# A change to a kernel

A Trainium2 kernel in raw Bass. Each change is traced through the code before it is run; then its result is given, and at the end why.

## The inputs

From the reference program:

~~~python
kernel_name = 'mk_seq_postln_d1_jaxref_r8_9094c1'
~~~

The reference program's inputs, by name, type and shape:

~~~text
L0_attn_x: float32 [2, 512, 512]
L0_attn_in_proj_w: float32 [18560, 512]
L0_attn_conv_w: float32 [10240, 1, 4]
L0_attn_conv_b: float32 [10240]
L0_attn_dt_bias: float32 [128]
L0_attn_A_log: float32 [128]
L0_attn_D: float32 [128]
L0_attn_norm_w: float32 [8192]
L0_attn_out_proj_w: float32 [512, 8192]
L0_ffn_lora_A: float32 [8, 16, 512]
L0_ffn_lora_B: float32 [8, 512, 16]
L0_ffn_W: float32 [512, 512]
L0_ffn_bias: float32 [512]
L0_ffn_lora_weights: float32 [8]
~~~

## The kernel

This version passes the check below. Parts that the changes do not touch are left out, as marked.

~~~python
import concourse.bass as bass
from concourse import mybir
from contextlib import ExitStack
F32 = mybir.dt.float32
F32R = mybir.dt.float32r
ALU = mybir.AluOpType
ACT = mybir.ActivationFunctionType
AX = mybir.AxisListType
P = 128
BATCH, SEQ, HID = 2, 512, 512
TOK = BATCH * SEQ
KC = HID // P
HEADS, HD, NST, GROUPS, TAPS = 128, 64, 128, 8, 4
INTER = HEADS * HD
CHUNKS = TOK // P
CPB = CHUNKS // BATCH
UNITS = 2 * GROUPS
UH = HEADS // UNITS
UT = UH * HD // P
GW = INTER // GROUPS
EPS = 1e-5
TILE_GATE, TILE_HS, TILE_B, TILE_C, TILE_DT = 0, INTER // P, 2 * INTER // P, 2 * INTER // P + GROUPS, 2 * INTER // P + 2 * GROUPS
WORK = [
# ... lines 24 to 29 left out
FIRST = [("DT", 0, (0, 1)), ("B", 0, (0, 1)), ("G0", 0, (0,)), ("C", 0, (0, 1)), ("G0", 1, (0,)), ("H", 0, (0, 1)),
         ("H", 1, (0, 1)), ("H", 2, (0, 1)), ("H", 3, (0, 1)), ("G0", 2, (0,)), ("G0", 3, (0,))]
class Tile:
    def __init__(self, kind, j, batches, n, item, e):
        self.kind, self.j, self.batches, self.n, self.item, self.e = kind, j, batches, n, item, e
def _tiles(work, e):
# ... lines 36 to 39 left out
    return out, n, item
_pro, PRE_TILES, PRE_ITEMS = _tiles([(1, 7, w) for w in FIRST], 1)
PROLOGUE = [t for _, _, t in _pro]
_all, GRP_TILES, GRP_ITEMS = _tiles([(e, c, w) for e in range(2) for c in range(8) for w in WORK[e][c]], 0)
STEP_TILES = [[[t for te, tc, t in _all if (te, tc) == (e, c)] for c in range(8)] for e in range(2)]
LOOP_TILES = [t for _, _, t in _all]
BANKS = 3
assert PRE_ITEMS % BANKS == 0 and GRP_ITEMS % BANKS == 0 and GRP_TILES % 2 == 0
WO_LOADS = {STEP_TILES[0][4][0].n: (0, 1, (0, 1, 2, 3)), STEP_TILES[1][4][0].n: (1, 0, (0, 1)), 2: (0, 0, (2, 3))}
def wait(eng, sem, value):
    if not (isinstance(value, int) and value <= 0):
        eng.wait_ge(sem, value)
def bcast(ap, at, n):
    dims = [list(d) for d in ap.ap]
    return bass.AP(tensor=ap.tensor, offset=ap.offset, ap=dims[:at] + [[0, n]] + dims[at:])
def mixer_ffn_kernel(nc, x_t, x_tok, w_t, unit_chan, group_chan, dt_bias, a_log, wo_t,
                     ffn_w, lora_a, lora_b, lora_w, ffn_bias, eye, upper, out):
    ctx = ExitStack()
    with ctx:
        def sb(name, shape, dt=F32):
            return ctx.enter_context(nc.sbuf_tensor(name, shape, dt))
        def sem(name):
            return ctx.enter_context(nc.semaphore(name))
        def pair(name):
            return [sem(f"{name}{i}") for i in range(2)]
        acum_d = nc.dram_tensor("acum_d", (CHUNKS, HEADS, P), F32, kind="Internal").ap()
        eacum_d = nc.dram_tensor("eacum_d", (CHUNKS, 2, HEADS // 2, P), F32, kind="Internal").ap()
        elast_d = nc.dram_tensor("elast_d", (HEADS, CHUNKS), F32, kind="Internal").ap()
        tok_d = nc.dram_tensor("tok_d", (P, UNITS, 3 * CHUNKS * UH), F32, kind="Internal").ap()
# ... lines 69 to 113 left out
        proj = [ctx.enter_context(nc.psum_tensor(f"proj{i}", [P, SEQ], F32)) for i in range(BANKS)]
        p_hid = ctx.enter_context(nc.psum_tensor("p_hid", [P, UH, HD], F32))
        p_yd = ctx.enter_context(nc.psum_tensor("p_yd", [P, UT, P], F32))
        p_st = ctx.enter_context(nc.psum_tensor("p_st", [P, 512], F32))
        p_out = ctx.enter_context(nc.psum_tensor("p_out", [P, HID], F32))
        p_misc = ctx.enter_context(nc.psum_tensor("p_misc", [P, 512], F32))
# ... lines 120 to 123 left out
        x_hi_ready, x_lo_ready = sem("x_hi_ready"), sem("x_lo_ready")
        w_hi_ready, w_lo_ready = sem("w_hi_ready"), sem("w_lo_ready")
        wo_hi_ready, wo_lo_ready = sem("wo_hi_ready"), sem("wo_lo_ready")
        proj_ready = sem("proj_ready")
# ... lines 128 to 162 left out
        G = GROUPS - 1
        FFN_BANK = lambda t: proj[1 + t % 2][:]
        block = ctx.enter_context(nc.Block())
        def step(g, e, c):
            return g * 16 + (8 * e + c)
        def carried(g, e, c):
            return g * 12 + (6 * e + 3 * (c // CPB) + c % CPB)
        def updates(g, e, c):
            return g * 12 + (6 * e + 3 * (c // CPB) + min(c % CPB + 1, 3))
        def bslot(c):
            return c - c // CPB
        def decays(g, e, c):
            return g * 8 + (4 * e + 2 * (c // CPB) + min(c % CPB, 2))
        def after(e, c):
            return (0, e, c + 1) if c < 7 else ((0, 1, 0) if e == 0 else (1, 0, 0))
        def ahead(e, c, n):
            k = 8 * e + c + n
            return k // 16, k % 16 // 8, k % 8
        def dslot(c):
            return 0 if c % 2 else 1 + c // 2 % 2
        def decay_round(g, e, c):
            return 8 * g + (4 * e + c // 2 + 1) if c % 2 else 4 * g + (2 * e + c // 4 + 1)
        def tile_n(g, t):
            return t.n if g is None else g * GRP_TILES + (PRE_TILES + t.n)
        def item_n(g, t, i):
            return t.item + i if g is None else g * GRP_ITEMS + (PRE_ITEMS + t.item + i)
        def bank(t, i):
            return (t.item + i) % BANKS
        def bank_use(g, t, i):
            k = (t.item + i) // BANKS + 1
            return k if g is None else g * (GRP_ITEMS // BANKS) + (PRE_ITEMS // BANKS + k)
        def conv_n(g, t, i):
            if g is None:
                return sum(2 for s in PROLOGUE if s.kind in "BCH" and s.n < t.n) + i + 1
            before = sum(2 for s in LOOP_TILES if s.kind in "BCH" and s.n < t.n)
            return g * (2 * (2 * UT + 2)) + (2 * (UT + 2) + before + i + 1)
        def unit_of(g, t):
# ... lines 200 to 202 left out
        def uslot_of(t):
            return t.e if t.kind == "G1" else 1 - t.e
        def wslot(g, t):
            return (t.n if g is None else PRE_TILES + t.n) % 2
        def tiles_of(e, c, last):
            return [t for t in STEP_TILES[e][c] if not (last and e == 1 and t.kind != "G1")]
        def split_after(e, c, i, last):
            n = STEP_TILES[e][c][i].n + 2
            off, t = divmod(n, GRP_TILES)
            t = LOOP_TILES[t]
            if last and (off or (t.e == 1 and t.kind != "G1")):
                return None
            return off, t
        def groups(body):
            for g in range(GROUPS):
                body(g, g == GROUPS - 1)
        def raw_round(g, t):
            return t.n // 2 + 1 if g is None else g * (GRP_TILES // 2) + ((PRE_TILES + t.n) // 2 + 1)
        def wo_src(j):
            return wo_raw[:, j, :] if j < 2 else c_new[:, (j - 2) * HID:(j - 1) * HID]
# ... lines 223 to 226 left out
        def free_w(eng, g, t):
            seq = PROLOGUE if g is None else LOOP_TILES
            k = t.n - 2
            if k >= 0:
                eng.wait_ge(proj_ready, item_n(g, seq[k], len(seq[k].batches) - 1) + 1)
            elif g is not None:
# ... lines 233 to 235 left out
                else:
                    p = LOOP_TILES[k]
                    eng.wait_ge(proj_ready, item_n(g - 1, p, len(p.batches) - 1) + 1)
        def load_unit(q, u, slot):
# ... lines 240 to 246 left out
        def load_channels(q, u, slot):
            q.dma_start(uch[:, slot, :], unit_chan[bass.ds(u, 1)].rearrange("o p n -> p (o n)")).then_inc(unit_loaded[slot], 16)
# ... lines 249 to 264 left out
        def _(sp):
            def load_w(g, t):
                n = tile_n(g, t) - 1
                if g is None and t.n < 2:
                    n = 0
                wait(sp, w_hi_ready, n)
                wait(sp, w_lo_ready, n)
                sp.dma_start(raw[:, wslot(g, t), :], w_src(g, t)).then_inc(raw_loaded[wslot(g, t)], 16)
            def load_wo(g, e, j):
# ... lines 274 to 307 left out
            for j in range(2, UT):
                load_wo(0, 0, j)
            load_w(0, LOOP_TILES[0])
            sp.wait_ge(tok_laid, 4)
            sp.wait_ge(dt_laid, 1)
            sp.dma_start(tok_d.rearrange("p u n -> p (u n)"),
                         tok_all.rearrange("p u q c h -> p (u q c h)")).then_inc(toks_stored, 16)
            load_w(0, LOOP_TILES[1])
            def load_tile(g, t, last):
                if last and t.e == 1 and t.kind != "G1":
                    return
                load_w(g, t)
                if t.n in WO_LOADS:
                    off, we, js = WO_LOADS[t.n]
                    if not (last and off) and (g + off, we) != (0, 0):
                        for j in js:
                            load_wo(g + off, we, j)
            load_tile(0, LOOP_TILES[2], False)
            load_tile(0, LOOP_TILES[3], False)
            sp.wait_ge(toks_stored, 16)
            sp.wait_ge(tok_here, 1)
            sp.dma_start(acc[:], x_tok).then_inc(acc_loaded, 16)
            def body(g, last):
                for e in range(2):
                    for c in range(8):
                        o1, e1, c1 = ahead(e, c, 1)
                        if c1 % CPB and not (last and o1):
                            load_eac(sp, g + o1, e1, c1)
                        od, ed, cd = ahead(e, c, 2 if c % 2 else 4)
                        if not (last and od):
                            load_decay(sp, g + od, ed, cd)
                        for t in tiles_of(e, c, last):
                            off, n = divmod(t.n + 4, GRP_TILES)
                            if not (last and off):
                                load_tile(g + off, LOOP_TILES[n], last)
                        if c == 7 and not last:
                            load_channels(sp, 2 * g + (e + 2), e)
                            load_unit(sp, 2 * g + (e + 2), e)
                        if e == 0 and c == 4 and not last:
                            load_group(sp, g + 1)
                        if last and (e, c) == (0, 7):
                            for dst, src in ((ffn_w_sb, ffn_w), (lora_a_sb, lora_a), (lora_b_sb, lora_b),
                                             (bias_sb, bass.AP(tensor=ffn_bias.tensor, offset=0, ap=[[0, P], [1, HID]])),
                                             (lw[:], lora_w)):
                                sp.dma_start(dst, src).then_inc(ffn_loaded, 16)
# ... lines 353 to 361 left out
        def _(pe):
            def project(g, t):
                n = tile_n(g, t)
                ws = wslot(g, t)
                pe.wait_ge(w_hi_ready, n + 1)
                pe.wait_ge(w_lo_ready, n + 1)
                for i, b in enumerate(t.batches):
                    dst = proj[bank(t, i)]
                    wait(pe, proj_free[bank(t, i)], bank_use(g, t, i) - 1)
                    cols = slice(b * SEQ, (b + 1) * SEQ)
                    for k in range(KC):
                        if t.kind == "DT":
                            pe.wait_ge(x_lo_ready, KC * i + k + 1)
                        nc.tensor.matmul(dst[:], w_hi[:, ws, k, :], x_hi[:, k, cols], start=(k == 0), stop=False)
                        nc.tensor.matmul(dst[:], w_hi[:, ws, k, :], x_lo[:, k, cols], start=False, stop=False)
                        mm = nc.tensor.matmul(dst[:], w_lo[:, ws, k, :], x_hi[:, k, cols], start=False, stop=(k == KC - 1))
                    mm.then_inc(proj_ready, 1)
            def front(g, e, c):
                u = 2 * g + e
                wait(pe, xdt_ready, step(g, e, c))
                if c == 0 or c == CPB:
                    pe.wait_ge(hs_ready, 8 * u + (8 if c else 7 if u else 4))
                for j in range(UT):
                    mm = nc.tensor.transpose(p_hid[:, 2 * j:2 * j + 2, :].rearrange("p a b -> p (a b)"),
                                             hs[:, e, j, c * P:(c + 1) * P], ident[:])
                mm.then_inc(hid_ready, 1)
                if e == 0:
                    if c % CPB == 0:
                        pe.wait_ge(b_ready, 2 * g + 2)
                        pe.wait_ge(c_ready, 2 * g + 2)
                    wait(pe, cb_taken, 8 * g + c)
                    wait(pe, var_taken, 8 * g - 2 + min(c, 2))
                    cols = slice(c * P, (c + 1) * P)
                    mm = nc.tensor.matmul(p_misc[:, 0:P], bT[:, cols], cT[:, cols], start=True, stop=True)
                    if c % CPB != CPB - 1:
                        mm = nc.tensor.transpose(p_misc[:, P:2 * P], bT[:, cols], ident[:])
                    mm.then_inc(cb_ready, 1)
# ... lines 399 to 426 left out
                mm.then_inc(yoff_ready, 1)
            def norm_sum(g, c, last):
                pe.wait_ge(sqs_ready, step(g, 1, c) + 1)
                pe.wait_ge(cb_taken, 8 * g + (8 if c < 6 or last else c + 3))
                wait(pe, var_taken, 8 * g + c)
                if last:
                    nc.tensor.matmul(p_misc[:, 2 * P:2 * P + 1], sqs[:, c, :], ones[:], start=True, stop=False)
                mm = nc.tensor.matmul(p_misc[:, 2 * P:2 * P + 1], last_sqs(c) if last else sqs[:, c, :], ones[:], start=not last, stop=True)
                mm.then_inc(var_ready, 1)
            def to_tokens(n, src):
                banks = [p_hid[:].rearrange("p a b -> p (a b)"), p_yd[:].rearrange("p a b -> p (a b)")]
                for h in range(2):
                    if n == 2:
                        pe.wait_ge(dt_turned, h + 1)
                    else:
                        wait(pe, tok_laid, n + h - 3)
                    for i in range(4):
                        mm = nc.tensor.transpose(banks[h][:, i * P:(i + 1) * P], src[:, (4 * h + i) * P:(4 * h + i + 1) * P], ident[:])
                    mm.then_inc(pe_pre, 1)
            def fold_lora(k):
                if k == 0:
                    pe.wait_ge(ffn_loaded, 80)
                    pe.wait_ge(coef_ready, 1)
                    for tile in LOOP_TILES:
                        if tile.kind == "G1" and tile.e == 1:
                            pe.wait_ge(proj_free[bank(tile, 0)], bank_use(G, tile, 0))
                wait(pe, w_folded, k - 1)
                nc.tensor.matmul(FFN_BANK(k), lora_a_sb[:, k * P:(k + 1) * P], lora_b_sb, start=True, stop=False)
                nc.tensor.matmul(FFN_BANK(k)[:, k * P:(k + 1) * P], ident[:], ident[:], start=False, stop=True).then_inc(lora_ready, 1)
            def turn(t):
                pe.wait_ge(centred, t + 1)
                wait(pe, yt_copied, t)
                for k in range(KC):
                    mm = nc.tensor.transpose(proj[0][:, k * P:(k + 1) * P], acc[:, t, k * P:(k + 1) * P], ident[:])
                mm.then_inc(ln_turned, 1)
            def ffn(t):
                pe.wait_ge(w_folded, KC)
                wait(pe, ffn_sum, t - 1)
                pe.wait_ge(yt_copied, t + 1)
                for k in range(KC):
                    mm = nc.tensor.matmul(FFN_BANK(t), yT(t)[:, k, :], ffn_w_sb[:, k, :], start=(k == 0), stop=(k == KC - 1))
                mm.then_inc(ffn_out, 1)
            def running_sums():
                for h, psum in enumerate((p_st, p_out)):
                    pe.wait_ge(dt_turned, h + 1)
                    for i in range(4):
                        c = 4 * h + i
                        mm = nc.tensor.matmul(psum[:, i * P:(i + 1) * P], sc[1][:, c * P:(c + 1) * P], tri[:], start=True, stop=True)
                    mm.then_inc(summed, 1)
            for t in PROLOGUE[:4]:
                project(None, t)
            pe.wait_ge(cst_loaded, 64)
            pe.wait_ge(dve_pre, 5)
            to_tokens(0, sc[0])
            project(None, PROLOGUE[4])
            running_sums()
            project(None, PROLOGUE[5])
            pe.wait_ge(scanned, 2)
            to_tokens(2, sc[2])
            project(None, PROLOGUE[6])
            pe.wait_ge(act_pre, 5)
            to_tokens(4, sc[4])
            for t in PROLOGUE[7:10]:
                project(None, t)
            pe.wait_ge(tok_laid, 4)
            pe.wait_ge(pool_pre, 1)
            front(0, 0, 0)
            project(None, PROLOGUE[10])
            def body(g, last):
                for e in range(2):
                    for c in range(8):
                        s = step(g, e, c)
                        todo = list(tiles_of(e, c, last))
                        ffn_step = last and e == 1
                        if c % CPB and not (ffn_step and c > 1):
                            carried_out(g, e, c)
                        if todo:
                            project(g, todo.pop(0))
                        if e == 1 and c > 1:
                            norm_sum(g, c - 2, last)
                        elif e == 0 and c < 2 and not (g == 0):
                            norm_sum(g - 1, 6 + c, False)
                        pe.wait_ge(xdt_ready, s + 1)
                        pe.wait_ge(mix_ready, s + 1)
                        wait(pe, y_ready, s)
                        for h in range(UH):
                            mm = nc.tensor.matmul(p_yd[(h % 2) * HD:(h % 2 + 1) * HD, h // 2, :],
                                                  xdt[:, h, :], decay[:, dslot(c), h, :], start=True, stop=True)
                        mm.then_inc(yd_ready, 1)
                        off, ne, ncn = after(e, c)
                        if not (last and off):
                            front(g + off, ne, ncn)
                        if c % CPB != CPB - 1:
                            pe.wait_ge(xd_ready, updates(g, e, c))
                            wait(pe, yoff_scaled, carried(g, e, c))
                            xh, xl = xd_hi[:].rearrange("p a b -> p (a b)"), xd_lo[:].rearrange("p a b -> p (a b)")
                            nc.tensor.matmul(p_st[:], b_hi[:, bslot(c), :], xh, start=True, stop=False)
                            nc.tensor.matmul(p_st[:], b_hi[:, bslot(c), :], xl, start=False, stop=False)
                            nc.tensor.matmul(p_st[:], b_lo[:, bslot(c), :], xh, start=False, stop=True).then_inc(st_ready, 1)
                        if ffn_step and c >= 4:
                            ffn(c - 4)
                        if ffn_step and c in (4, 5, 6):
                            carried_out(g, e, c + 1)
                        if ffn_step and c >= 3:
                            turn(c - 3)
                        if c == 1:
                            for t in todo:
                                project(g, t)
                            todo = []
                            if ffn_step:
                                carried_out(g, e, 2)
                        if c:
                            project_out(g, e, c - 1)
                            if last and (e, c) == (1, 7):
                                norm_sum(g, 6, True)
                        elif e:
                            project_out(g, 0, 7)
                        elif not (g == 0):
                            project_out(g - 1, 1, 7)
                        for t in todo:
                            project(g, t)
                        if ffn_step and c == 2:
                            carried_out(g, e, 3)
                            fold_lora(0)
                            fold_lora(1)
                        if ffn_step and c == 3:
                            fold_lora(2)
                            fold_lora(3)
# ... lines 555 to 565 left out
        def _(act):
            def split_hi(g, t):
                s = wslot(g, t)
                act.wait_ge(raw_loaded[s], 16 * raw_round(g, t))
                free_w(act, g, t)
                nc.scalar.activation(w_hi[:, s].rearrange("p a b -> p (a b)"), raw[:, s, :], ACT.Copy).then_inc(w_hi_ready, 1)
            def drain_proj(g, t, items=(0, 1)):
                for i, b in enumerate(t.batches):
                    if i not in items:
                        continue
                    act.wait_ge(proj_ready, item_n(g, t, i) + 1)
                    src = proj[bank(t, i)][:]
                    u, us = unit_of(g, t), uslot_of(t)
                    cols = slice(b * SEQ, (b + 1) * SEQ)
                    if t.kind in ("G0", "G1"):
                        wait(act, gated, 8 * u if t.kind == "G1" else 8 * u - 4)
                        nc.scalar.activation(gate[:, b, t.j, :], src, ACT.Silu).then_inc(proj_free[bank(t, i)], 1)
                        continue
                    if t.kind == "H":
                        wait(act, gated, 8 * u - 8)
                        dst, w, bias = hs[:, us, t.j, cols], conv_w(us, t.j, 3), conv_w(us, t.j, 4)
                        act.wait_ge(unit_loaded[us], chan_count(g, t))
                    else:
                        k = "BC".index(t.kind)
                        if t.kind == "C":
                            wait(act, c_ready, 0 if g is None else 2 * g + 2)
                            wait(act, wo_lo_ready, 0 if g is None else (2 * g + 2) * UT)
                        dst, w, bias = (bT, c_new)[k][:, cols], gch[:, k, 3:4], gch[:, k, 4:5]
                        act.wait_ge(group_loaded, 16 if g is None else 16 * g + 32)
                    nc.scalar.activation(dst, src, ACT.Identity, scale=w, bias=bias).then_inc(tap3_done, 1)
            def silus(g, tiles, items=(0, 1)):
                for t in tiles:
                    for i, b in enumerate(t.batches):
                        if i not in items:
                            continue
                        cols = slice(b * SEQ, (b + 1) * SEQ)
                        act.wait_ge(proj_free[bank(t, i)], bank_use(g, t, i))
                        if t.kind == "H":
                            v = hs[:, uslot_of(t), t.j, cols]
                            nc.scalar.activation(v, v, ACT.Silu).then_inc(hs_ready, 1)
                        elif t.kind == "B":
                            nc.scalar.activation(bT[:, cols], bT[:, cols], ACT.Silu).then_inc(b_ready, 1)
                        else:
                            nc.scalar.activation(cT[:, cols], c_new[:, cols], ACT.Silu).then_inc(c_ready, 1)
            def lookahead(g, e, c, i, last):
                nxt = split_after(e, c, i, last)
                if nxt:
                    split_hi(g + nxt[0], nxt[1])
            def wo_split_hi(g, e, js):
                for j in js:
                    act.wait_ge(wo_loaded[j], 32 * g + 16 * (e + 1))
                    wait(act, out_ready, step(g, e, 0))
                    nc.scalar.activation(wo_hi[:, j, :], wo_src(j), ACT.Identity,
                                         scale=norm_w(e, j)).then_inc(wo_hi_ready, 1)
# ... lines 620 to 622 left out
            def normalize(t):
                act.wait_ge(shift_ready, t + 1)
                nc.scalar.activation(acc[:, t, :], acc[:, t, :], ACT.Identity, scale=rstd[:, 1, t:t + 1],
                                     bias=shift[:, t:t + 1]).then_inc(normed, 1)
            def copy_turned(t):
                act.wait_ge(ln_turned, t + 1)
                wait(act, ffn_out, t - 1)
                nc.scalar.activation(yT(t), proj[0][:].rearrange("p (k l) -> p k l", k=KC),
                                     ACT.Copy).then_inc(yt_copied, 1)
            def gaps(g, e, c):
                act.wait_ge(decay_loaded[dslot(c)], 16 * decay_round(g, e, c))
                if c == 0 and not (2 * g + e == 0):
                    act.wait_ge(unit_loaded[e], 48 * g + 32)
                for h in range(UH):
                    ins = nc.scalar.activation(decay[:, dslot(c), h, :], decay[:, dslot(c), h, :], ACT.Relu, scale=-1.0,
                                               bias=tok[:, e, 0, c, h:h + 1])
                ins.then_inc(gap_ready, 1)
            def high_gated(s):
                wait(act, out_ready, s)
                nc.scalar.activation(g_hi[:].rearrange("p a b -> p (a b)"), y[:].rearrange("p a b -> p (a b)"),
                                     ACT.Copy).then_inc(ghi_ready, 1)
            def save_half(g, c):
                act.wait_ge(out_ready, step(g, 0, c) + 1)
                wait(act, out_added, 8 * g - 7 + c)
                nc.scalar.activation(half[:, c, :], p_out[:], ACT.Copy).then_inc(half_saved, 1)
            def exps(c):
                nc.scalar.activation(decay[:, dslot(c)], decay[:, dslot(c)], ACT.Exp, scale=-1.0).then_inc(exp_ready, 1)
            def lay_tokens(n, q):
                banks = [p_hid[:].rearrange("p a b -> p (a b)"), p_yd[:].rearrange("p a b -> p (a b)")]
                for h in range(2):
                    act.wait_ge(pe_pre, 2 * n + h + 1)
                    nc.scalar.activation(tok_all[:, :, q, 4 * h:4 * h + 4, :].rearrange("p u c h -> p c u h"),
                                         banks[h].rearrange("p (c u h) -> p c u h", c=4, u=UNITS),
                                         ACT.Copy).then_inc(tok_laid, 1)
            for dst, src in ((small[:, 0:1], dt_bias), (small[:, 1:2], a_log), (ident[:], eye), (tri[:], upper)):
                act.dma_start(dst, src).then_inc(cst_loaded, 16)
            load_group(act, 0)
            load_channels(act, 0, 0)
            load_channels(act, 1, 1)
            for b in range(BATCH):
                for k in range(KC):
                    cols = slice(b * SEQ, (b + 1) * SEQ)
                    act.wait_ge(x_loaded[b][k], 16)
                    nc.scalar.activation(x_hi[:, k, cols], x_raw[:, k, cols], ACT.Copy).then_inc(x_hi_ready, 1)
            act.wait_ge(cst_loaded, 64)
            nc.scalar.activation(small[:, 2:3], small[:, 1:2], ACT.Exp).then_inc(act_pre, 1)
            for b in range(BATCH):
                act.wait_ge(proj_ready, b + 1)
                nc.scalar.activation(sc[0][:, b * SEQ:(b + 1) * SEQ], proj[b][:], ACT.Identity,
                                     bias=small[:, 0:1]).then_inc(proj_free[b], 1)
            act.wait_ge(dve_pre, 1)
            nc.scalar.activation(sc[2], sc[1], ACT.Exp).then_inc(act_pre, 1)
            act.wait_ge(act_pre, 2)
            act.wait_ge(pool_pre, 1)
            nc.scalar.activation(sc[3], sc[2], ACT.Identity, bias=ones[:]).then_inc(act_pre, 1)
            drain_proj(None, PROLOGUE[1], (0,))
            act.wait_ge(act_pre, 3)
            nc.scalar.activation(sc[4], sc[3], ACT.Ln).then_inc(act_pre, 1)
            drain_proj(None, PROLOGUE[1], (1,))
            drain_proj(None, PROLOGUE[2])
            drain_proj(None, PROLOGUE[3])
            silus(None, [PROLOGUE[1]])
            for h, psum in enumerate((p_hid, p_yd)):
                act.wait_ge(pe_pre, h + 1)
                nc.scalar.activation(sc[1][:, h * SEQ:(h + 1) * SEQ], psum[:].rearrange("p a b -> p (a b)"), ACT.Copy).then_inc(dt_turned, 1)
            drain_proj(None, PROLOGUE[4])
            silus(None, [PROLOGUE[3]])
            act.wait_ge(scanned, 2)
            act.dma_start(acum_d.rearrange("c h l -> h c l"), sc[2].rearrange("h (c l) -> h c l", c=CHUNKS)).then_inc(acum_stored, 16)
            drain_proj(None, PROLOGUE[5], (0,))
            v = sc[4].rearrange("p (c l) -> p c l", c=CHUNKS)
            a = sc[2].rearrange("p (c l) -> p c l", c=CHUNKS)
            act.wait_ge(dve_pre, 3)
            for c in range(CHUNKS):
                ins = nc.scalar.activation(v[:, c, :], a[:, c, :], ACT.Exp, scale=-1.0, bias=a[:, c, P - 1:P])
            ins.then_inc(act_pre, 1)
            drain_proj(None, PROLOGUE[5], (1,))
            nc.scalar.activation(elc[:], a[:, :, P - 1:P].rearrange("p c o -> p (c o)"), ACT.Exp).then_inc(act_pre, 1)
            nc.scalar.activation(sc[3], sc[2], ACT.Exp).then_inc(act_pre, 1)
            lay_tokens(1, 0)
            act.wait_ge(act_pre, 7)
            for h2 in range(2):
                act.dma_start(eacum_d[:, h2].rearrange("c a l -> a c l"),
                              sc[3][h2:HEADS:2].rearrange("a (c l) -> a c l", c=CHUNKS)).then_inc(eacum_stored, 16)
            act.dma_start(elast_d, elc[:]).then_inc(eacum_stored, 16)
            drain_proj(None, PROLOGUE[6], (0,))
            lay_tokens(2, 2)
            drain_proj(None, PROLOGUE[6], (1,))
            act.wait_ge(tok_laid, 4)
            act.wait_ge(dt_laid, 1)
            nc.scalar.activation(tok[:].rearrange("p s q c h -> p s (q c h)"),
                                 tok_all[:, 0:2].rearrange("p s q c h -> p s (q c h)"), ACT.Copy).then_inc(tok_here, 1)
            drain_proj(None, PROLOGUE[7], (0,))
            act.wait_ge(tok_here, 1)
            gaps(0, 0, 0)
            drain_proj(None, PROLOGUE[7], (1,))
            act.wait_ge(gap_ready, 1)
            exps(0)
            drain_proj(None, PROLOGUE[8], (0,))
            silus(None, PROLOGUE[5:8], (0,))
            drain_proj(None, PROLOGUE[8], (1,))
            silus(None, PROLOGUE[8:9], (0,))
            drain_proj(None, PROLOGUE[9])
            silus(None, PROLOGUE[5:9], (1,))
            wo_split_hi(0, 0, range(UT))
            drain_proj(None, PROLOGUE[10])
            gaps(0, 0, 2)
            act.wait_ge(w_hi_ready, PRE_TILES + 2)
            def body(g, last):
                for e in range(2):
                    for c in range(8):
                        s = step(g, e, c)
                        off, ne, ncn = after(e, c)
                        tiles = tiles_of(e, c, last)
                        if e == 1 and c == 7 and not last:
                            act.wait_ge(yoff_ready, carried(g, 1, 7))
                            silus(g, [t for t in LOOP_TILES if t.kind == "C"])
                        if tiles:
                            drain_proj(g, tiles[0])
                            lookahead(g, e, c, 0, last)
                        if c == 1 and (g, e) != (0, 0):
                            wo_split_hi(g, e, (2, 3))
                        o2, e2, c2 = ahead(e, c, 2)
                        if c % 2:
                            o3, e3, c3 = ahead(e, c, 3)
                            if not (last and o3):
                                gaps(g + o3, e3, c3)
                        else:
                            gaps(g, e, c + 1)
                            act.wait_ge(gap_ready, s + (2 if last and o2 else 3))
                            exps(c + 1)
                            if not (last and o2):
                                exps(c2)
                        late = c == 1 or (last and e == 1)
                        act.wait_ge(gated, s + 1)
                        wait(act, sqs_ready, s)
                        nc.scalar.activation(ysq[:], y[:], ACT.Square).then_inc(sq_ready, 1)
                        if not late:
                            high_gated(s)
                        if e == 0 and c > 1:
                            save_half(g, c - 1)
                        elif e == 1 and c == 0:
                            save_half(g, 7)
                        if c == 0 and (g, e) != (0, 0):
                            wo_split_hi(g, e, (0, 1))
                        for i, t in enumerate(tiles[1:], 1):
                            lookahead(g, e, c, i, last)
                            drain_proj(g, t)
                        silus(g, [t for t in tiles if t.kind == "H"])
                        if (e, c) == (1, 2) and not last:
                            silus(g, [t for t in LOOP_TILES if t.kind == "B"])
                        if last and e == 1 and c >= 3:
                            copy_turned(c - 3)
                        if late:
                            high_gated(s)
                        if last and e == 1:
                            if c >= 2:
                                centre(c - 2)
                            if c >= 5:
                                normalize(c - 5)
                        if e == 0 and c == 1:
                            save_half(g, 0)
            groups(body)
            copy_turned(5)
            centre(6)
            normalize(3)
            copy_turned(6)
            normalize(4)
            centre(7)
            copy_turned(7)
            normalize(5)
            normalize(6)
        @block.gpsimd
        def _(pool):
            def split_lo(g, t):
                s = wslot(g, t)
                pool.wait_ge(w_hi_ready, tile_n(g, t) + 1)
                nc.gpsimd.tensor_tensor(w_lo[:, s].rearrange("p a b -> p (a b)"), raw[:, s, :],
                                        w_hi[:, s].rearrange("p a b -> p (a b)").bitcast(F32), ALU.subtract).then_inc(w_lo_ready, 1)
            def split_both(g, t):
                s = wslot(g, t)
                pool.wait_ge(raw_loaded[s], 16 * raw_round(g, t))
                free_w(pool, g, t)
                nc.gpsimd.tensor_copy(w_hi[:, s].rearrange("p a b -> p (a b)"), raw[:, s, :]).then_inc(w_hi_ready, 1)
                split_lo(g, t)
            def decay_hidden(g, e, c):
                if c % CPB == CPB - 1:
                    return
                pool.wait_ge(xdt_ready, step(g, e, c) + 1)
                wait(pool, st_ready, updates(g, e, c) - 1)
                n = updates(g, e, c)
                nc.gpsimd.tensor_tensor(xd[:], xdt[:], bcast(tok[:, e, 2, c, :], 2, HD), ALU.mult).then_inc(xd_scaled, 1)
                pool.wait_ge(xd_scaled, n)
                nc.gpsimd.tensor_copy(xd_hi[:], xd[:]).then_inc(xdhi_ready, 1)
                pool.wait_ge(xdhi_ready, n)
                nc.gpsimd.tensor_tensor(xd_lo[:], xd[:], xd_hi[:].bitcast(F32), ALU.subtract).then_inc(xd_ready, 1)
            def skip(g, e, c):
                if c == 0 or c == CPB:
                    u = 2 * g + e
                    pool.wait_ge(hs_ready, 8 * u + (8 if c else 7 if u else 4))
                nc.gpsimd.tensor_tensor(dh[:], hs[:, e, :, c * P:(c + 1) * P], bcast(d_skip(e), 2, P), ALU.mult
                                        ).then_inc(dskip_done if c % CPB else dh_ready, 1)
            nc.gpsimd.memset(ones[:], 1.0)
            nc.gpsimd.memset(minus_half[:], -0.5).then_inc(pool_pre, 1)
            pool.wait_ge(pool_pre, 1)
            for t in PROLOGUE[:6]:
                split_both(None, t)
            pool.wait_ge(dt_turned, 2)
            nc.gpsimd.tensor_copy(tok_all[:, :, 1, :, :].rearrange("p u c h -> p c u h"),
                                  sc[1].rearrange("p (c u h) -> p c u h", c=CHUNKS, u=UNITS)).then_inc(dt_laid, 1)
            for t in PROLOGUE[6:]:
                split_both(None, t)
            split_both(0, LOOP_TILES[0])
            split_both(0, LOOP_TILES[1])
            pool.wait_ge(tok_here, 1)
            skip(0, 0, 0)
            decay_hidden(0, 0, 0)
            pool.wait_ge(unit_loaded[0], 32)
            def body(g, last):
                for e in range(2):
                    for c in range(8):
                        s = step(g, e, c)
                        off, ne, ncn = after(e, c)
                        if c % CPB:
                            pool.wait_ge(dskip_done, carried(g, e, c))
                            pool.wait_ge(yoff_scaled, carried(g, e, c))
                            nc.gpsimd.tensor_tensor(dh[:], dh[:], eac[:], ALU.add).then_inc(dh_ready, 1)
                        if c % CPB in (1, 2):
                            pool.wait_ge(yoff_ready, carried(g, e, c))
                            pool.wait_ge(state_ready, updates(g, e, c) - 1)
                            nc.gpsimd.tensor_tensor(state[:], state[:], bcast(elast[:, e, :, c], 2, HD), ALU.mult).then_inc(state_decayed, 1)
                        tiles = tiles_of(e, c, last)
                        for i, t in enumerate(tiles):
                            nxt = split_after(e, c, i, last)
                            if nxt:
                                split_lo(g + nxt[0], nxt[1])
                            if i == 0:
                                gate_y(g, e, c)
                                lagged_rms(g, e, c)
                                if not (last and off):
                                    skip(g + off, ne, ncn)
                                    decay_hidden(g + off, ne, ncn)
                        if not tiles:
                            gate_y(g, e, c)
                            lagged_rms(g, e, c)
                            if not (last and off):
                                skip(g + off, ne, ncn)
                                decay_hidden(g + off, ne, ncn)
                        if last and e == 1 and c >= 2:
                            rstd_of(0, c - 2)
                        if last and e == 1 and c >= 5:
                            rstd_of(1, c - 5)
                            shift_of(c - 5)
            def gate_y(g, e, c):
                pool.wait_ge(y_ready, step(g, e, c) + 1)
                if c == CPB:
                    for t in [t for t in LOOP_TILES if t.kind == "G1" and t.e == e]:
                        pool.wait_ge(proj_free[bank(t, 0)], bank_use(g, t, 0))
                elif c == 0:
                    tiles = [t for t in LOOP_TILES if t.kind == "G0" and t.e == 1 - e]
                    gg = g if e else g - 1
                    if g == 0 and e == 0:
                        gg, tiles = None, [t for t in PROLOGUE if t.kind == "G0"]
                    for t in tiles:
                        pool.wait_ge(proj_free[bank(t, 0)], bank_use(gg, t, 0))
                nc.gpsimd.tensor_tensor(y[:], y[:], gate[:, c // CPB, :, (c % CPB) * P:(c % CPB + 1) * P],
# ... lines 889 to 917 left out
        def _(dve):
# ... lines 919 to 935 left out
            def front(g, e, c):
                dve.wait_ge(hid_ready, step(g, e, c) + 1)
                wait(dve, xd_scaled, carried(g, e, c))
                nc.vector.tensor_tensor(xdt[:], p_hid[:], bcast(tok[:, e, 1, c, :], 2, HD), ALU.mult).then_inc(xdt_ready, 1)
                if e == 0:
                    dve.wait_ge(cb_ready, 8 * g + c + 1)
                    wait(dve, mix_ready, step(g, 0, c) - 8 + 1)
                    if c % CPB == CPB - 1:
                        nc.vector.tensor_tensor(cb[:, c, :], p_misc[:, 0:P], tri[:], ALU.mult).then_inc(cb_taken, 1)
                    else:
                        nc.vector.tensor_copy(b_hi[:, bslot(c), :], p_misc[:, P:2 * P]).then_inc(bhi_ready, 1)
                        nc.vector.tensor_tensor(cb[:, c, :], p_misc[:, 0:P], tri[:], ALU.mult)
                        dve.wait_ge(bhi_ready, 6 * g + bslot(c) + 1)
                        nc.vector.tensor_tensor(b_lo[:, bslot(c), :], p_misc[:, P:2 * P], b_hi[:, bslot(c), :].bitcast(F32),
                                                ALU.subtract).then_inc(cb_taken, 1)
            def mix(g, e, c):
                dve.wait_ge(exp_ready, step(g, e, c) + 1)
                dve.wait_ge(cb_taken, 8 * g + (c + 1 if e == 0 else 8))
                nc.vector.tensor_tensor(decay[:, dslot(c)], decay[:, dslot(c)], bcast(cb[:, c, :], 1, UH), ALU.mult).then_inc(mix_ready, 1)
# ... lines 955 to 962 left out
            def wo_split_lo(g, e, js):
                for j in js:
                    dve.wait_ge(wo_hi_ready, (2 * g + e) * UT + (j + 1))
                    nc.vector.scalar_tensor_tensor(out=wo_lo[:, j, :], in0=wo_src(j), scalar=norm_w(e, j),
                                                   in1=wo_hi[:, j, :].bitcast(F32), op0=ALU.mult, op1=ALU.subtract).then_inc(wo_lo_ready, 1)
# ... lines 968 to 978 left out
                dve.wait_ge(out_summed, 8 * g + c + 1)
                wait(dve, out_added, 8 * g + c)
                nc.vector.scalar_tensor_tensor(out=acc[:, c, :], in0=half[:, c, :], scalar=rs[:, c:c + 1], in1=acc[:, c, :],
                                               op0=ALU.mult, op1=ALU.add).then_inc(out_added, 1)
            def ln_stats_1(w, t):
                if w == 0:
                    dve.wait_ge(out_added, 8 * G + t + 1)
                else:
                    dve.wait_ge(ffn_sum, t + 1)
                nc.vector.bn_stats(stats[:, w, :], acc[:, t, :]).then_inc(bn_done[w], 1)
            def ln_stats_2(w, t):
                dve.wait_ge(bn_done[w], 2 * t + 1)
                nc.vector.bn_aggr(mv[:, w, :], stats[:, w, :]).then_inc(bn_done[w], 1)
            def ln_stats_3(w, t):
                dve.wait_ge(bn_done[w], 2 * t + 2)
                mean = nc.vector.tensor_scalar(minus_mean[:, w, t:t + 1], mv[:, w, 0:1], -1.0, None, ALU.mult)
                if w == 0:
                    mean.then_inc(mean_ready, 1)
                nc.vector.tensor_scalar(var_eps[:, w, t:t + 1], mv[:, w, 1:2], EPS, None, ALU.add).then_inc(ln_stats[w], 1)
            def ln_begin(w, t):
                ln_stats_1(w, t)
                ln_stats_2(w, t)
                ln_stats_3(w, t)
            def add_ffn(t):
                dve.wait_ge(ffn_out, t + 1)
                dve.wait_ge(ln_rstd[0], t + 1)
                nc.vector.scalar_tensor_tensor(out=acc[:, t, :], in0=FFN_BANK(t), scalar=rstd[:, 0, t:t + 1], in1=bias_sb,
                                               op0=ALU.mult, op1=ALU.add).then_inc(ffn_sum, 1)
            def fold_weight(k):
                dve.wait_ge(lora_ready, k + 1)
                nc.vector.tensor_tensor(ffn_w_sb[:, k, :], ffn_w_sb[:, k, :], FFN_BANK(k), ALU.add).then_inc(w_folded, 1)
            count = [0]
            def chain(ins):
                count[0] += 1
                ins.then_inc(dve_pre, 1)
                dve.wait_ge(dve_pre, count[0])
            pre_taps = iter([(t, i, shift) for t in PROLOGUE if t.kind in "BCH" for i in range(BATCH) for shift in (1, 2, 3)])
            def taps(n):
                for _ in range(n):
                    tap(None, *next(pre_taps))
            for b in range(BATCH):
                for k in range(KC):
                    cols = slice(b * SEQ, (b + 1) * SEQ)
                    dve.wait_ge(x_hi_ready, KC * b + k + 1)
                    nc.vector.tensor_tensor(x_lo[:, k, cols], x_raw[:, k, cols], x_hi[:, k, cols].bitcast(F32),
                                            ALU.subtract).then_inc(x_lo_ready, 1)
            for b in range(BATCH):
                dve.wait_ge(proj_free[b], 1)
            chain(nc.vector.scalar_tensor_tensor(out=sc[1], in0=sc[0], scalar=-1.0, in1=sc[0], op0=ALU.mult, op1=ALU.min))
            dve.wait_ge(act_pre, 3)
            chain(nc.vector.scalar_tensor_tensor(out=sc[5], in0=sc[3], scalar=1.0, in1=sc[2], op0=ALU.subtract, op1=ALU.subtract))
            taps(3)
            dve.wait_ge(act_pre, 4)
            chain(nc.vector.tensor_tensor(sc[6], sc[4], sc[5], ALU.subtract))
            taps(3)
            chain(nc.vector.scalar_tensor_tensor(out=sc[5], in0=sc[0], scalar=0.0, in1=sc[6], op0=ALU.max, op1=ALU.add))
            chain(nc.vector.tensor_scalar(sc[0], sc[5], 100.0, 0.0, ALU.min, ALU.max))
            taps(6)
            for h, psum in enumerate((p_st, p_out)):
                dve.wait_ge(summed, h + 1)
                nc.vector.tensor_scalar(sc[2][:, h * SEQ:(h + 1) * SEQ], psum[:], small[:, 2:3], -1.0, ALU.mult,
                                        ALU.mult).then_inc(scanned, 1)
            taps(24)
            front(0, 0, 0)
            mix(0, 0, 0)
            wo_split_lo(0, 0, (0, 1))
            def body(g, last):
                for e in range(2):
                    for c in range(8):
                        s = step(g, e, c)
                        off, ne, ncn = after(e, c)
                        tiles = [t for t in tiles_of(e, c, last) if t.kind in "BCH"]
                        more = not (last and off)
                        rest = tiles
                        if tiles and tiles[0] is STEP_TILES[e][c][0]:
                            rest = tiles[1:]
                        else:
                            tiles = []
                        if tiles:
                            tap(g, tiles[0], 0, 1)
                            tap(g, tiles[0], 0, 2)
                            tap(g, tiles[0], 0, 3)
                        if e == 1 and c == 7:
                            take_var(g, 5)
                        elif e == 0 and c < 2 and g > 0:
                            take_var(g - 1, 6 + c)
                        if c == 1 and (g, e) != (0, 0):
                            wo_split_lo(g, e, (1,))
                        dve.wait_ge(yd_ready, s + 1)
                        dve.wait_ge(dh_ready, s + 1)
                        wait(dve, ghi_ready, s)
                        wait(dve, sq_ready, s)
                        wait(dve, glo_ready, s)
                        nc.vector.tensor_tensor(y[:], p_yd[:], dh[:], ALU.add).then_inc(y_ready, 1)
                        if e == 1 and 1 < c < 7:
                            take_var(g, c - 2)
                        if c % CPB != CPB - 1:
                            dve.wait_ge(st_ready, updates(g, e, c))
                            pst = p_st[:].rearrange("p (a b) -> p a b", a=UH)
                            if c % CPB:
                                dve.wait_ge(state_decayed, decays(g, e, c))
                                nc.vector.tensor_tensor(state[:], state[:], pst, ALU.add).then_inc(state_ready, 1)
                            else:
                                nc.vector.tensor_copy(state[:], pst).then_inc(state_ready, 1)
                        if c == 1 and (g, e) != (0, 0):
                            wo_split_lo(g, e, (2, 3))
                        if tiles:
                            tap(g, tiles[0], 1, 1)
                        if more:
                            front(g + off, ne, ncn)
                        if tiles:
                            tap(g, tiles[0], 1, 2)
# ... lines 1091 to 1168 left out
def kernel(L0_attn_x, L0_attn_in_proj_w, L0_attn_conv_w, L0_attn_conv_b, L0_attn_dt_bias, L0_attn_A_log, L0_attn_D,
# ... lines 1170 to 1173 left out
    def lay(a):
        return np.ascontiguousarray(np.asarray(a))
# ... lines 1176 to 1201 left out
    ins = [nc.dram_tensor(k, a.shape, mybir.dt.from_np(a.dtype), kind="ExternalInput").ap() for k, a in arrays.items()]
    out = nc.dram_tensor("out", (CHUNKS, P, HID), F32, kind="ExternalOutput").ap()
# ... lines 1204 to 1207 left out
~~~

## The check

Each version is built for the chip and then run in the instruction-level simulator with its race detector on. The run must end, and the outputs must be finite and agree with the reference within bounds. A version can fail by a data race, a semaphore race, a deadlock, NaN or inf, wrong values, a read of memory that it has not written, or a refusal by the build. The simulator fills memory that was never written with NaN and refuses most reads of bytes that still belong to an earlier tile.

## Change 1, to the kernel above

~~~diff
--- before.py
+++ after.py
@@ -678,9 +678,12 @@
             drain_proj(None, PROLOGUE[1], (0,))
             act.wait_ge(act_pre, 3)
             nc.scalar.activation(sc[4], sc[3], ACT.Ln).then_inc(act_pre, 1)
+            split_hi(None, PROLOGUE[3])
             drain_proj(None, PROLOGUE[1], (1,))
             drain_proj(None, PROLOGUE[2])
-            drain_proj(None, PROLOGUE[3])
+            drain_proj(None, PROLOGUE[3], (0,))
+            split_hi(None, PROLOGUE[5])
+            drain_proj(None, PROLOGUE[3], (1,))
             silus(None, [PROLOGUE[1]])
             for h, psum in enumerate((p_hid, p_yd)):
                 act.wait_ge(pe_pre, h + 1)
@@ -727,7 +730,8 @@
             wo_split_hi(0, 0, range(UT))
             drain_proj(None, PROLOGUE[10])
             gaps(0, 0, 2)
-            act.wait_ge(w_hi_ready, PRE_TILES + 2)
+            act.wait_ge(w_hi_ready, PRE_TILES + 1)
+            split_hi(0, LOOP_TILES[1])
             def body(g, last):
                 for e in range(2):
                     for c in range(8):
@@ -826,17 +830,20 @@
             nc.gpsimd.memset(minus_half[:], -0.5).then_inc(pool_pre, 1)
             pool.wait_ge(pool_pre, 1)
             for t in PROLOGUE[:6]:
-                split_both(None, t)
+                if t.n in (3, 5):
+                    split_lo(None, t)
+                else:
+                    split_both(None, t)
             pool.wait_ge(dt_turned, 2)
             nc.gpsimd.tensor_copy(tok_all[:, :, 1, :, :].rearrange("p u c h -> p c u h"),
                                   sc[1].rearrange("p (c u h) -> p c u h", c=CHUNKS, u=UNITS)).then_inc(dt_laid, 1)
             for t in PROLOGUE[6:]:
                 split_both(None, t)
             split_both(0, LOOP_TILES[0])
-            split_both(0, LOOP_TILES[1])
             pool.wait_ge(tok_here, 1)
+            decay_hidden(0, 0, 0)
             skip(0, 0, 0)
-            decay_hidden(0, 0, 0)
+            split_lo(0, LOOP_TILES[1])
             pool.wait_ge(unit_loaded[0], 32)
             def body(g, last):
                 for e in range(2):
~~~

### Trace

1. The hunks in order.
 - ACT prologue, after the Ln: `split_hi(None, PROLOGUE[3])` is added. It reads `raw` slot 1, writes `w_hi` slot 1 and increments `w_hi_ready`.
 - The drain of `PROLOGUE[3]` is cut into items 0 and 1, with `split_hi(None, PROLOGUE[5])` between them (slot 1 again).
 - ACT, before the body: the wait on `w_hi_ready` goes from PRE_TILES+2 to PRE_TILES+1, and `split_hi(0, LOOP_TILES[1])` follows.
 - Pool prologue: tiles 3 and 5 use only `split_lo`; the others keep `split_both`.
 - Pool: `split_both(0, LOOP_TILES[1])` is removed, `decay_hidden` now precedes `skip`, and `split_lo(0, LOOP_TILES[1])` follows both.

2. The numbers. FIRST has 11 tiles: DT 0, B 1, G0 2, C 3, G0 4, H 5 to 8, G0 9 and 10. `_tiles` is partly left out, but the asserts and the uses of `t.n` and `t.item` fit consecutive numbering. The items are DT 0,1; B 2,3; tile 2 is 4; C 5,6; tile 4 is 7; H0 8,9; and so on up to 17. PRE_ITEMS is 18, a multiple of 3, and PRE_TILES is 11. Banks are item mod 3.

3. Operands of the added ACT instruction. `nc.scalar.activation(w_hi[:, s]..., raw[:, s, :], ACT.Copy)` is the form the loop's lookahead already issues. It goes from SBUF to SBUF, with `w_hi` the same buffer under the same name. It is legal for ScalarE, and no space grows.

4. Does `split_hi` of tile 3 overwrite `w_hi` slot 1 too early? `act.wait_ge(raw_loaded[s], 16 * raw_round(g, t))` needs 16*(3//2+1) = 32 on slot 1. `free_w` has k = 1, so it waits for `proj_ready` >= 3+1 = 4, meaning both items of B are multiplied. PE began B only after `w_lo_ready` >= 2, so `split_lo(1)` has also read slot 1. The data are safe. For tile 5 the waits are `raw_loaded[1]` >= 48 and `proj_ready` >= 7, the last item of C. Safe likewise.

5. Can the ACT wait at tile 3 hang? B item 2 uses bank 2 for the first time. B item 3 uses bank 0 with use 2 and needs `proj_free[0]` >= 1, which the DT drain gives. The load of tile 3 waits for n = 2 on `w_hi_ready` and `w_lo_ready`, both from Pool tiles 0 and 1. Nothing there needs ACT past this point. The SP lines that issue these loads are left out; `load_w` itself is printed.

6. Can the ACT wait at tile 5 hang? `proj_ready` 7 needs item 6 in bank 0, use 3, so `proj_free[0]` >= 2, the release of B item 1. `tap` is left out, but its input from ACT, `drain_proj(None, PROLOGUE[1], (1,))`, is already issued, and so is the Ln that DVE awaits as `act_pre` 4. The load of tile 5 needs counts of 4, which Pool's `split_lo(3)` gives after ACT's tile 3. Then Pool's `pool.wait_ge(dt_turned, 2)` follows `split_lo` of tile 5, while ACT issues those copies after its split. No cycle shows.

7. `w_hi_ready` now has two incrementing engines in the prologue. Previously Pool alone made increments 1 to 13, and ACT began only after waiting for 13. Which increment makes the count 3? Pool's sequence for tile 2 is `nc.gpsimd.tensor_copy(w_hi...).then_inc(w_hi_ready, 1)`, then in `split_lo`: `pool.wait_ge(w_hi_ready, tile_n(g, t) + 1)`, which is >= 3. ACT's increment for tile 3 is meant to be number 4.

8. What orders ACT's tile 3 after Pool's tile 2? ACT waits for `raw_loaded[1]` >= 32, whose DMA was issued after `w_hi_ready` >= 2 and `w_lo_ready` >= 2. That covers tiles 0 and 1 only. It waits for `proj_ready` >= 4, and PE's `project` of tile 1 needs counts of 2 only. It has waited for `act_pre` >= 3, its own increment, and for `dve_pre` >= 1, which stems from DT. None of these includes tile 2's copy.

9. Could the Pool copy be held back long enough? It waits for `raw_loaded[0]` >= 32 and `proj_ready` >= 2. The load of tile 2 is a separate DMA, and none of ACT's waits includes Pool's copy of that tile. Then ACT may increment from 2 to 3 while Pool's copy of tile 2 is unfinished. The wait for >= 3 in Pool's `split_lo` is met by the wrong increment, and the subtraction reading `w_hi` slot 0 no longer has its producer's completion behind it. SP's next wait, `wait(sp, w_hi_ready, n)` with n = 3 for tile 4, has the same ambiguity, though its companion on `w_lo_ready` reaches 3 only through Pool.

10. Would the FIFO on Pool hide it? Each Q7 core reads its own partitions here, so values may come out right. The Trainium skill's GPSIMD page says completion gates whatever waits on the instruction's semaphore and does not hold back the next Pool instruction. The wait exists to be met by the copy, and ACT's increment can now meet it instead. That is a semaphore fault whichever values result.

11. The same question for tiles 4 and 5. Pool's `split_lo` of tile 4 waits for `w_hi_ready` >= 5. ACT's tile 5 follows `raw_loaded[1]` >= 48 (loads issued after counts of 4) and `proj_ready` >= 7 (tiles up to 3). Pool's copy of tile 4 waits for its load and `proj_ready` >= 5. Neither orders the other, so the fifth increment is also ambiguous. In the other direction the handover is sound: `split_lo(3)` awaits 4 before Pool can reach the copy of tile 4.

12. The late handover. `act.wait_ge(w_hi_ready, PRE_TILES + 1)` waits for 12, which covers Pool's copies through `LOOP_TILES[0]`, and ACT then makes 13. Pool increments `w_hi_ready` no more. `split_lo(0, LOOP_TILES[1])` waits for 13. This site carries the ordering wait that tiles 3 and 5 lack. `wslot` is 12%2 = 0 and the raw round is 7. The relevant branch of `free_w` is left out.

13. The Pool reorder. `decay_hidden(0, 0, 0)` waits for `xdt_ready` >= 1 from DVE `front(0, 0, 0)`, which needs `hid_ready` >= 1 from PE `front`, which needs `hs_ready` >= 4 and `tok_laid` >= 4 from ACT. None needs `dh` or the split of `LOOP_TILES[1]`. `dh_ready` is first needed in the bodies, DVE's among them. `updates(0,0,0) - 1` is 0, so no wait on `st_ready`. No cycle, and `tok_here` is awaited above.

14. Weighing. The shortened wait, the drain split and the Pool reorder hold. The first fault is at prologue tile 2: Pool's wait for `w_hi_ready` >= 3 can be met by ACT's tile 3 increment, with tiles 4 and 5 repeating it. The ordering is absent on every schedule, although a given timing may land the increments in the intended order. With the race detector on, the forecast is a semaphore race on `w_hi_ready`.

Verdict before the run: it fails with a semaphore race (chance of passing: 10 in 100).

### Result

The version failed with a semaphore race.

~~~text
SemaphoreRace: Activation (I-11405) increments semaphore 125:w_hi_ready from 3 to 4 and is not ordered after SP (I-69)'s wait for it >= 3, which can be met by Pool (I-15791) (incremented it to 3) and also by this update: on hardware the wait may pass after either.
~~~

## Trying a fix

Step 9 found it: SP (I-69) is the wait for 3 before tile 4's load, Pool (I-15791) is tile 2's copy, Activation (I-11405) is `split_hi(None, PROLOGUE[3])`. Step 11 names the twin at tile 5. ACT must wait for 3 and 5 first, as step 12's handover does for 12.

~~~diff
--- before.py
+++ after.py
@@ -679,8 +679,10 @@
             act.wait_ge(act_pre, 3)
             nc.scalar.activation(sc[4], sc[3], ACT.Ln).then_inc(act_pre, 1)
+            act.wait_ge(w_hi_ready, 3)
             split_hi(None, PROLOGUE[3])
             drain_proj(None, PROLOGUE[1], (1,))
             drain_proj(None, PROLOGUE[2])
             drain_proj(None, PROLOGUE[3], (0,))
+            act.wait_ge(w_hi_ready, 5)
             split_hi(None, PROLOGUE[5])
             drain_proj(None, PROLOGUE[3], (1,))
~~~

Increments 4 and 6 now follow Pool's 3 and 5, and Pool's `split_lo` waits already order 5 after 4 and 7 after 6. Pool's copies of tiles 2 and 4 need only DT's and tile 2's products, whose banks ACT's DT drain freed, so neither wait should close a cycle. Their loads precede those of tiles 3 and 5, likely on SP's one stream. Left-out loads around the late handover are the remaining risk, and a small one. Chance of passing: 88 in 100.

The patched version passed the check.

The pass confirms that the two waits remove the reported race and close no cycle in the simulator; the patched version was not run on a chip. The patch cures the fault and keeps every hunk of the change. It gives up the chance for ACT to split tiles 3 and 5 before Pool's copies of tiles 2 and 4 finish. The wait for 5 was not tested alone. That SP issues the loads in tile order is likely, resting on left-out lines.

## Why change 1 failed

Where every increment adds 1, as on `w_hi_ready`, an increment that a wait did not count is safe only when ordered after that wait or after the increments it counted. Before the change Pool alone made the prologue's increments, in order. After it, ACT's increment for tile 3 is ordered neither after SP's wait for 3 nor after Pool's copy of tile 2, whose increment that wait counts.

The chip's outcome is unclear. SP's companion wait on `w_lo_ready` guards the blamed load. Pool's own wait could pass early. Each core follows its own share on the same partitions, but by the Trainium skill's GPSIMD page the landed write is part of an instruction's completion, and completion gates only what waits on its semaphore.

The trace in hindsight. The forecast was right. Steps 8 and 9 decided it and hold: step 8 by listing what ACT had waited for and finding tile 2's copy in none of it, step 9 by adding SP's wait for tile 4, the one the message names. Step 14 put Pool's wait for 3 first, while the message reports SP's; the missing order is the same. The second site in step 11, tile 5 against tile 4, was never reported, and the patched version mends it together with the first. The patched version keeps the Pool reorder and the late ACT split, so its pass bears out steps 12 and 13. Steps 5, 6 and 12 touched left-out lines (SP's loads, `tap`, part of `free_w`).

To carry over. When some increments of a counting semaphore move from one engine to another, check, for each wait and each increment that it does not count, that the increment is ordered after that wait or after the increments that the wait counts. Here the data waits on the moved tile's own buffers did not give that order.
